# A change to a kernel

A Trainium2 kernel in Tile for eight cores. Each change is traced through the code before it is run; then its result is given, and at the end why.

## The inputs

From the reference program:

~~~python
kernel_name = 'mk_seq_postln_d1_jaxref_r8_65ff3b'
~~~

The reference program's inputs, by name, type and shape, before any split over the cores:

~~~text
L0_attn_hidden_states: bfloat16 [2, 1024, 128]
L0_attn_Wq: bfloat16 [128, 128]
L0_attn_bq: bfloat16 [128]
L0_attn_Wk: bfloat16 [128, 128]
L0_attn_bk: bfloat16 [128]
L0_attn_Wv: bfloat16 [128, 128]
L0_attn_bv: bfloat16 [128]
L0_ffn_ln1_g: bfloat16 [128]
L0_ffn_ln1_b: bfloat16 [128]
L0_ffn_ln2_g: bfloat16 [128]
L0_ffn_ln2_b: bfloat16 [128]
L0_ffn_wq: bfloat16 [128, 128]
L0_ffn_bq: bfloat16 [128]
L0_ffn_wk: bfloat16 [128, 128]
L0_ffn_bk: bfloat16 [128]
L0_ffn_wv: bfloat16 [128, 128]
L0_ffn_bv: bfloat16 [128]
L0_ffn_wo: bfloat16 [128, 128]
L0_ffn_bo: bfloat16 [128]
L0_ffn_gate_w: bfloat16 [128, 8]
L0_ffn_gate_b: bfloat16 [8]
L0_ffn_w1: bfloat16 [8, 128, 512]
L0_ffn_b1: bfloat16 [8, 512]
L0_ffn_w2: bfloat16 [8, 512, 128]
L0_ffn_b2: bfloat16 [8, 128]
~~~

## The kernel

This version passes the check below. Parts that the changes do not touch are left out, as marked.

~~~python
import contextlib
import math
import concourse.bass as bass
from concourse import mybir
BF = mybir.dt.bfloat16
F16 = mybir.dt.float16
F32 = mybir.dt.float32
I32 = mybir.dt.int32
U32 = mybir.dt.uint32
ACT = mybir.ActivationFunctionType
OP = mybir.AluOpType
AX = mybir.AxisListType
ENG = mybir.EngineType
EPS = 1e-5
SCALE = 1.0 / math.sqrt(8.0)
SHIFT2 = 50.0
FW = (130, 128)
ROWS, COVER = 2, 2
ACT_E = ((5, 6, 7), (1, 2, 4, 6, 7))
SUM_LO, SUM_HI = 1e-26, 1e30
GOOD = 8.0 * 128 * 64
def input_shard_spec():
    return {"L0_attn_hidden_states": ("core_a", None, None)}
def redo_with_row_max(tc, ins, out, w, j4, b4):
    nc = tc.nc
    ident, colb, xg = w["ident"], w["colb"], w["xg"]
    with (
        tc.sbuf_pool(name="r_const", bufs=1) as cp,
        tc.sbuf_pool(name="r_work", bufs=2) as wp,
        tc.psum_pool(name="r_S", bufs=1) as psS,
        tc.psum_pool(name="r_T", bufs=1) as psT,
        tc.psum_pool(name="r_M", bufs=2) as psM,
    ):
        f32 = lambda shape, name: cp.tile(shape, F32, name="r_" + name)
        tmp = lambda shape, name: wp.tile(shape, F32, tag=name, name="r_" + name)
        mm = lambda: psM.tile([128, 512], F32, tag="m", name="r_m")
        every = f32([128, 8, 256], "every")
        mine = f32([128, 256], "mine")
        fin_all = cp.tile([128, 8, 256], BF, name="r_finall")
        fin = cp.tile([128, 256], BF, name="r_fin")
        idf = f32([128, 128], "idf")
        nc.vector.tensor_copy(idf[:], ident[:])
# ... lines 43 to 69 left out
        nc.vector.tensor_tensor(out=dist[:], in0=dist[:], in1=dist[:], op=OP.mult)
        nc.vector.tensor_scalar(dist[:], dist[:], 1.5, None, op0=OP.is_gt)
        nc.vector.tensor_tensor(out=dist[:], in0=dist[:], in1=row[:], op=OP.mult)
        nc.vector.tensor_tensor(out=dist[:], in0=dist[:], in1=key[:], op=OP.mult)
        nc.vector.tensor_scalar(dist[:], dist[:], 0.5, -1e30, op0=OP.is_gt, op1=OP.mult)
        WT = cp.tile([128, 3, 128], BF, name="r_WT")
        XT = cp.tile([128, 1024], BF, name="r_XT")
        KT, V, Qm = f32([128, 1024], "KT"), f32([128, 8, 128], "V"), f32([128, 2, 16, 128], "Qm")
        pt = psT.tile([128, 2048], BF, tag="t", name="r_t")
# ... lines 79 to 83 left out
        pt = psT.tile([128, 2048], BF, tag="t", name="r_t")
# ... lines 85 to 87 left out
        def queries(t, wq, bias, src):
            p = mm()
            nc.tensor.matmul(p[:, 0:128], wq, src, start=True, stop=True)
            q = tmp([128, 128], "q")
            nc.vector.tensor_scalar(q[:], p[:, 0:128], bias, None, op0=OP.add)
            for h in range(16):
                nc.vector.tensor_scalar(Qm[:, t, h, :], q[:], hm[:, h : h + 1], None, op0=OP.mult)
        def attend(t, mask):
            o = tmp([128, 128], "o")
            for h in range(16):
                s = psS.tile([128, 1024], F32, tag="s", name="r_s")
# ... lines 99 to 101 left out
                sm = tmp([128, 1024], "sm")
                if mask is None:
                    nc.vector.tensor_scalar(sm[:], s[:], SCALE, None, op0=OP.mult)
                else:
                    nc.vector.tensor_scalar(sm[:], s[:], SCALE, None, op0=OP.mult)
                    nc.vector.tensor_tensor(
                        out=sm[:].rearrange("p (b k) -> p b k", k=64), in0=sm[:].rearrange("p (b k) -> p b k", k=64),
                        in1=mask.unsqueeze(2).broadcast_to([128, 16, 64]), op=OP.add,
                    )
                mx = tmp([128, 1], "mx")
                nc.vector.tensor_reduce(out=mx[:], in_=sm[:], op=OP.max, axis=AX.X)
                nc.vector.tensor_scalar(mx[:], mx[:], -1.0, None, op0=OP.mult)
                p = tmp([128, 1024], "p")
                total = tmp([128, 1], "total")
                nc.scalar.activation(p[:], sm[:], ACT.Exp, bias=mx[:])
                nc.vector.tensor_reduce(out=total[:], in_=p[:], op=OP.add, axis=AX.X)
                ptr = psT.tile([128, 1024], F32, tag="t", name="r_tf")
# ... lines 119 to 129 left out
                nc.vector.reciprocal(rec[:], total[:])
                nc.vector.tensor_scalar(o[:, h * 8 : h * 8 + 8], po[:, 0:8], rec[:], None, op0=OP.mult)
            return o
        def normalise(dst, y):
            st, mv, rs = tmp([128, 6], "st"), tmp([128, 2], "mv"), tmp([128, 1], "rs")
            nc.vector.bn_stats(st[:], y)
            nc.vector.bn_aggr(mv[:], st[:])
            nc.scalar.activation(rs[:], mv[:, 1:2], ACT.Ln, bias=eps[:])
            nc.scalar.activation(rs[:], rs[:], ACT.Exp, scale=-0.5)
            nc.vector.tensor_scalar(dst, y, mv[:, 0:1], rs[:], op0=OP.subtract, op1=OP.mult)
        def transposed(src):
            p = mm()
            nc.tensor.transpose(p[:, 0:128], src, idf[:])
            return p
        res = cp.tile([128, 2, 128], BF, name="r_res")
# ... lines 145 to 147 left out
        nc.vector.tensor_tensor(
            out=y[:], in0=res[:], in1=w["bvb"][:].unsqueeze(1).broadcast_to([128, 2, 128]), op=OP.add
        )
        x1 = f32([128, 2, 128], "x1")
# ... lines 152 to 154 left out
        for i in range(2):
            p = mm()
            sl = slice(i * 512, i * 512 + 512)
            nc.tensor.matmul(p[:], WT[:, 1, :], XT[:, sl], start=True, stop=True)
            nc.vector.tensor_scalar(KT[:, sl], p[:], vcol(1), None, op0=OP.add)
        for c in range(8):
            p = mm()
# ... lines 162 to 175 left out
        with tc.collective(
            replica_groups=[list(range(8))], shared_outs=[every[:], fin_all[:]], sems=2
        ) as cc:
            inc = cc.remote_dma_broadcast_einops(every[:], mine[:], remote_sem=cc.sems[0], repeat="R p f -> S p R f")
# ... lines 180 to 184 left out
            for i in range(2):
                p = mm()
                sl = slice(i * 512, i * 512 + 512)
                nc.tensor.matmul(p[:], wf[:, 1, :], keys[:, sl], start=True, stop=True)
                nc.vector.tensor_scalar(KT[:, sl], p[:], vcol(5), None, op0=OP.add)
            for c in range(8):
                p = mm()
                nc.tensor.matmul(p[:, 0:128], keys[:, c * 128 : c * 128 + 128], wf[:, 2, :], start=True, stop=True)
                nc.vector.tensor_copy(V[:, c, :], p[:, 0:128])
            bvc = f32([128, 128], "bvc")
            nc.vector.tensor_copy(bvc[:], vec[:, 8:9].broadcast_to([128, 128]))
            bo2 = f32([128, 128], "bo2")
            p = mm()
            nc.tensor.matmul(p[:, 0:128], bvc[:], wf[:, 3, :], start=True, stop=True)
            nc.vector.tensor_tensor(out=bo2[:], in0=p[:, 0:128], in1=w["bob"][:], op=OP.add)
            vtf, B1C, b2f = f32([32, 128], "vtf"), f32([128, 32], "B1C"), f32([8, 128], "b2f")
# ... lines 201 to 205 left out
            for t in range(2):
                o = attend(t, None)
                p = transposed(o[:])
                oT = tmp([128, 128], "oT")
# ... lines 210 to 223 left out
                ix = wp.tile([128, 8], U32, tag="ix", name="r_ix")
# ... lines 225 to 227 left out
                nc.vector.tensor_tensor(
                    out=oh[:], in0=w["iota"][:], in1=ix[:, 0:1].broadcast_to([128, 8]), op=OP.is_equal
                )
                p = transposed_rows = mm()
# ... lines 232 to 266 left out
def kernel(tc, ins, outs):
    out = outs[0]
    with tc.sbuf_pool(name="const", bufs=1) as cp:
        flag, kept = main_pass(tc, ins, out, cp)
        with tc.If(flag):
            redo_with_row_max(tc, ins, out, kept, kept["j4"], kept["b4"])
def main_pass(tc, ins, out, cp):
    nc = tc.nc
    A = lambda n: ins["L0_attn_" + n]
    Fn = lambda n: ins["L0_ffn_" + n]
    x2 = A("hidden_states")[0, :, :]
    AD = F16
# ... lines 279 to 284 left out
    ):
        spool = contextlib.ExitStack()
        psS = spool.enter_context(tc.psum_pool(name="psS", bufs=2))
        every = [cp.tile([128, 8, 128], AD, name=f"every{t}") for t in range(2)]
        fin_all = [cp.tile([128, 8, FW[t]], BF, name=f"fin{t}") for t in range(2)]
        mine = [cp.tile([128, 128], AD, name=f"mine{t}") for t in range(2)]
        fin = [cp.tile([128, FW[t]], BF, name=f"fmine{t}") for t in range(2)]
        xg = cp.tile([128, 8, 128], BF, name="xg")
        xsrc = x2.rearrange("(p c) f -> p c f", c=8)
        wqkv = cp.tile([128, 3, 128], BF, name="wqkv")
        colb = cp.tile([128, 9], BF, name="colb")
        col = lambda i, ap: nc.sync.dma_start(out=colb[:, i : i + 1], in_=ap[:].unsqueeze(1))
        ident = cp.tile([128, 128], BF, name="ident")
# ... lines 298 to 308 left out
        hm = cp.tile([128, 16], AD, name="hm")
# ... lines 310 to 319 left out
        warm = cp.tile([128, 512], BF, name="warm")
        nc.vector.memset(warm[:], 0.0)
        pid = nc.partition_id()
        pw = psS.tile([128, 1024], F32, tag="S", name="pw")
        def keep_pe(k, tile=pw, n=512):
            for _ in range(k):
                nc.tensor.matmul(tile[:, 0:n], warm[:, 0:128], warm[:, 0:n], start=True, stop=True)
        keep_pe(2)
        j4 = pid % 4
        b4 = (pid // 4) * 4
        xb = cp.tile([128, 2, 128], BF, name="xb")
        nc.sync.dma_start(out=xb[:, 0, :], in_=x2[bass.ds(j4 * 192 + 128, 128), :])
        bvb = cp.tile([128, 128], BF, name="bvb")
        nc.sync.dma_start(out=bvb[:], in_=A("bv")[:].unsqueeze(0).broadcast_to([128, 128]))
        nc.sync.dma_start(out=xb[0:64, 1, :], in_=x2[bass.ds(j4 * 192 + 256, 64), :])
        for g, base in enumerate((0, 960, 64, 896)):
# ... lines 336 to 342 left out
        w2x = cp.tile([128, 4, 128], BF, name="w2x")
# ... lines 344 to 350 left out
        bob = cp.tile([128, 128], BF, name="bob")
        nc.sync.dma_start(out=bob[:], in_=Fn("bo")[:].unsqueeze(0).broadcast_to([128, 128]))
        col(6, Fn("ln2_g"))
        col(7, Fn("ln2_b"))
        gw = cp.tile([128, 8], BF, name="gw")
        nc.sync.dma_start(out=gw[:], in_=Fn("gate_w")[:, :])
        gb = cp.tile([128, 8], BF, name="gb")
        nc.sync.dma_start(out=gb[:], in_=Fn("gate_b")[:].unsqueeze(0).broadcast_to([128, 8]))
        b2s = cp.tile([8, 128], BF, name="b2s")
        nc.sync.dma_start(out=b2s[:], in_=Fn("b2")[:, :])
        vt = cp.tile([32, 128], BF, name="vt")
        nc.sync.dma_start(out=vt[:], in_=Fn("b1").rearrange("e (c f) -> (e c) f", f=128))
        w1s = cp.tile([128, 8, 512], BF, name="w1s")
        w2s = cp.tile([128, 32, 128], BF, name="w2s")
        def load_experts():
            nc.vector.tensor_copy(w1s[:, 0, 0:1], mine[1][:, 0:1])
            nc.sync.dma_start(out=w1s[:], in_=Fn("w1").rearrange("e h f -> h e f"))
        def load_experts2():
            nc.vector.tensor_copy(w2s[:, 0, 0:1], every[0][:, 0, 0:1])
            nc.sync.dma_start(out=w2s[:], in_=Fn("w2").rearrange("e (c f) h -> f (e c) h", f=128))
        V1 = cp.tile([128, 11, 16, 9], BF, name="V1")
        V2 = cp.tile([128, 8, 16, 9], BF, name="V2")
# ... lines 373 to 375 left out
        hm4 = cp.tile([128, 4], F32, name="hm4")
        bqm = cp.tile([128, 4], F32, name="bqm")
        HM4 = cp.tile([128, 4, 128], AD, name="HM4")
        nc.vector.tensor_reduce(out=hm4[:], in_=hm[:].rearrange("p (r a) -> p a r", a=4), op=OP.add, axis=AX.X)
        nc.vector.tensor_copy(HM4[:], hm4[:].unsqueeze(2).broadcast_to([128, 4, 128]))
        VEC = cp.tile([128, 9], F32, name="VEC")
        nc.gpsimd.tensor_copy(VEC[:, 0:1], colb[:, 0:1])
        nc.gpsimd.tensor_tensor(out=bqm[:], in0=hm4[:], in1=colb[:, 0:1].broadcast_to([128, 4]), op=OP.mult)
        HM = cp.tile([128, 16, 128], AD, name="HM")
        for h in (8, 12, 0, 4):
            nc.gpsimd.tensor_copy(HM[:, h : h + 4, :], hm[:, h : h + 4].unsqueeze(2).broadcast_to([128, 4, 128]))
        bq1, _, g1, b1l, bq2, _, g2, b2l, _ = [VEC[:, i : i + 1] for i in range(9)]
        ones = cp.tile([128, 1], BF, name="ones")
        nc.gpsimd.memset(ones[:], 1.0)
        nc.gpsimd.memset(fin[0][:, 128:130], 0.0)
        iota = cp.tile([128, 8], U32, name="iota")
        nc.gpsimd.iota(iota[:], pattern=[[1, 8]], base=0, channel_multiplier=0)
        ident16 = cp.tile([128, 128], AD, name="ident16")
        nc.gpsimd.tensor_copy(ident16[:], ident[:])
        identf = cp.tile([128, 128], F32, name="identf")
        nc.gpsimd.tensor_copy(identf[:], ident[:])
        mhalf = cp.tile([128, 1], F32, name="mhalf")
        nc.gpsimd.memset(mhalf[:], -0.5)
        epst = cp.tile([128, 1], F32, name="epst")
        nc.gpsimd.memset(epst[:], EPS)
        WT = cp.tile([128, 3, 128], BF, name="WT")
        XT = cp.tile([128, 1088], BF, name="XT")
        KT = cp.tile([128, 1088], AD, name="KT")
        KC = cp.tile([128, 128], AD, name="KC")
        Qs = cp.tile([128, 256], AD, name="Qs")
        KW = cp.tile([128, 320], AD, name="KW")
        Qm4 = cp.tile([128, 4, 128], AD, name="Qm4")
        Qm = cp.tile([128, 2, 16, 128], AD, name="Qm")
        blk = lambda T: T[:, 64:1088].rearrange("p (b k) -> p b k", k=64)
        XTv = XT[:, 64:1088].rearrange("k (p c) -> k c p", c=8)
        pts = [
            psO.tile([128, 1024], BF, tag="O", name="pt0"),
            psO.tile([128, 1024], BF, tag="O", name="pt1"),
            psS.tile([128, 2048], BF, tag="S", name="pt2"),
            psM.tile([128, 1024], BF, tag="m", name="pt3"),
        ]
        ptw = psM.tile([128, 1024], BF, tag="m", name="ptw")
        def xtr(c):
            off = c % 2 * 128
            nc.tensor.transpose(pts[c // 2][:, off : off + 128], xg[:, c, :], ident[:])
        def unpack(g):
            copy = (nc.vector.tensor_copy, nc.scalar.copy)[g % 2]
            copy(XTv[:, 2 * g : 2 * g + 2, :], pts[g][:, 0:256].rearrange("k (c p) -> k c p", p=128))
        def wtr(i, tile, off):
            nc.tensor.transpose(tile[:, off : off + 128], wqkv[:, i, :], ident[:])
# ... lines 426 to 439 left out
        def mask_heads(dst, q, h0, h1):
            nc.vector.tensor_tensor(
                out=dst[:, h0:h1, :], in0=q.unsqueeze(1).broadcast_to([128, h1 - h0, 128]), in1=HM[:, h0:h1, :],
                op=OP.mult,
            )
        pkc = psM.tile([128, 512], F32, tag="m", name="pkc")
# ... lines 446 to 448 left out
        pqa = psO.tile([128, 512], F32, tag="O", name="pqa")
        nc.tensor.matmul(pqa[:, 0:128], WT[:, 0, :], qwin(128), start=True, stop=True)
        pq = psM.tile([128, 512], F32, tag="m", name="pq")
        nc.tensor.matmul(pq[:, 0:192], WT[:, 0, :], qwin(192), start=True, stop=True)
        pkw = psO.tile([128, 512], F32, tag="O", name="pkw")
# ... lines 454 to 460 left out
        nc.vector.scalar_tensor_tensor(
            out=Qm4[:, 2:4, :], in0=pq[:, 0:128].unsqueeze(1).broadcast_to([128, 2, 128]), scalar=bq1,
            in1=HM4[:, 2:4, :], op0=OP.add, op1=OP.mult,
        )
        nc.scalar.copy(KW[:], pkw[:, 0:320])
        nc.vector.tensor_scalar(Qs[:, 0:192], pq[:, 0:192], bq1, None, op0=OP.add)
        ptv = psM.tile([128, 1024], BF, tag="m", name="ptwv")
        nc.tensor.transpose(ptv[:, 0:128], wqkv[:, 2, :], ident[:])
# ... lines 469 to 471 left out
        def kfull(i):
            pk = psM.tile([128, 512], F32, tag="m", name="pkf")
            nc.tensor.matmul(pk[:], WT[:, 1, :], XT[:, 64 + i * 512 : i * 512 + 576], start=True, stop=True)
            nc.vector.tensor_copy(KT[:, 64 + i * 512 : i * 512 + 576], pk[:])
        r4 = lambda ap: ap.rearrange("p (c h d) -> p c h d", h=16, d=8)
        win = lambda T, blk0: T[:, bass.ds(j4 * 192 + 128 + 64 * blk0, 128)]
        def key_cols(T, c):
            if c < 8:
                return T[:, c * 128 : c * 128 + 128]
            return win(T, {8: 0, 9: 2, 10: 3}[c])
        def vproj(chunks, s0, pool, tag):
            n = len(chunks)
            pv = pool.tile([128, 512], F32, tag=tag, name="pv")
            for i, c in enumerate(chunks):
                nc.tensor.matmul(pv[:, i * 128 : i * 128 + 128], key_cols(XT, c), WT[:, 2, :], start=True, stop=True)
            return pv
        def vA():
            pv = vproj([0, 8, 9], 0, psM, "m")
            nc.vector.tensor_copy(V1[:, 0, :, 0:8], pv[:, 0:128].rearrange("p (h d) -> p h d", d=8))
            nc.vector.tensor_copy(V1[:, 8:10, :, 0:8], r4(pv[:, 128:384]))
        def qB():
            pq = psM.tile([128, 512], F32, tag="m", name="pqg")
            for i, (lo, hi, st) in enumerate(((0, 16, 15), (1, 15, 13))):
                nc.tensor.matmul(
                    pq[:, i * 32 : i * 32 + 32], WT[:, 0, :],
                    blk(XT).rearrange("k b (p c) -> k b p c", c=4)[:, lo:hi:st, :, bass.ds(j4, 1)], start=True, stop=True,
                )
            nc.vector.tensor_scalar(Qs[:, 192:256], pq[:, 0:64], bq1, None, op0=OP.add)
            mask_heads(Qm[:, 1], Qs[:, 128:256], 0, 8)
            mask_heads(Qm[:, 1], Qs[:, 128:256], 8, 16)
        def vB(chunks):
            pv = vproj(chunks, 0, psM, "m")
            if chunks[-1] == 10:
                nc.vector.tensor_copy(V1[64:128, 10, :, 0:8], pv[64:128, 384:512].rearrange("p (h d) -> p h d", d=8))
                chunks = chunks[:-1]
            n = len(chunks)
            nc.vector.tensor_copy(V1[:, chunks[0] : chunks[0] + n, :, 0:8], r4(pv[:, 0 : n * 128]))
        xbv = cp.tile([128, 2, 128], F32, name="xbv")
        def resid():
            nc.gpsimd.tensor_tensor(
                out=xbv[:], in0=xb[:], in1=bvb[:].unsqueeze(1).broadcast_to([128, 2, 128]), op=OP.add
            )
        def vecs():
            nc.gpsimd.tensor_copy(VEC[:, 1:9], colb[:, 1:9])
        chk = cp.tile([128, 4, 16], F32, name="chk")
        def safe_count():
            cl = wp.tile([128, 4, 16], F32, tag="cl", name="cl")
            nc.gpsimd.tensor_scalar(cl[:], chk[:], SUM_LO, SUM_HI, op0=OP.max, op1=OP.min)
            nc.vector.tensor_tensor(out=cl[:], in0=cl[:], in1=chk[:], op=OP.is_equal)
            with nc.allow_low_precision("a count up to 64"):
                nc.vector.tensor_reduce(out=fin[0][:, 128:129], in_=cl[:], op=OP.add, axis=AX.XY)
        def all_safe():
            pc = psM.tile([128, 512], F32, tag="m", name="pc")
            nc.tensor.matmul(pc[0:1, 0:8], ones[:], fin_all[0][:, :, 128], start=True, stop=True)
            tot = cp.tile([1, 1], F32, name="tot")
            nc.vector.tensor_reduce(out=tot[:], in_=pc[0:1, 0:8], op=OP.add, axis=AX.X)
            bad = cp.tile([1, 1], I32, name="bad")
            nc.vector.tensor_scalar(bad[:], tot[:], GOOD, None, op0=OP.not_equal)
            return nc.values_load(bad[:], min_val=0, max_val=1, skip_runtime_bounds_check_because="a comparison result")
        with tc.collective(
            replica_groups=[list(range(8))],
            shared_outs=[every[0][:], every[1][:], fin_all[0][:], fin_all[1][:]],
            sems=4,
        ) as cc:
            class Job:
                def __init__(self, pair, KQ, O, V, shift, fix, tot, sset):
                    self.pair, self.KQ, self.O, self.V = pair, KQ, O, V
                    self.shift, self.fix, self.tot, self.sset = shift, fix, tot, sset
                def S(self):
                    self.s = psS.tile([128, 1024], F32, tag="S", name="S")
                    self.pieces, calls = [], []
                    for k, unit in enumerate(self.pair):
                        off = 512 * k
                        for i, (vc, q0, nq, hs) in enumerate(unit):
                            n = len(hs) * nq
                            calls.append((i, k, vc, q0, nq, hs, off, n))
                            self.pieces.append((off, nq, vc, q0, hs))
                            off += n
                        self.width = off
                    for (i, k, vc, q0, nq, hs, off, n) in sorted(calls):
                        nc.tensor.matmul(
                            self.s[:, off : off + n], *self.KQ(vc, hs, q0, nq), start=True, stop=True,
                        )
                def E(self):
                    self.p = pp.tile([128, 1024], BF, tag="P", name="P")
                    w = self.width
                    nc.scalar.activation(self.p[:, 0:w], self.s[:, 0:w], ACT.Exp, bias=self.shift, scale=SCALE)
                def F(self):
                    return any([self.fix(self.p, off, nq, vc, hs) for (off, nq, vc, q0, hs) in self.pieces])
                def PV(self):
                    O, sset = self.O(), self.sset
                    for (off, nq, vc, q0, hs) in self.pieces:
                        if len(hs) == 16:
                            assert sset
                            for r in range(4):
                                nc.tensor.matmul(
                                    O[:, 16 + 4 * r : 20 + 4 * r, :], self.p[:, off + r * 128 : off + r * 128 + 128],
                                    V1[:, vc, 4 * r : 4 * r + 4, :], start=False, stop=(vc == 6), skip_group_check=True,
                                )
                            continue
                        for a, h in enumerate(hs):
                            n = sset.get(h, 0) + nq
                            first = not sset
                            sset[h] = n
                            nc.tensor.matmul(
                                O[q0 : q0 + nq, h, :], self.p[:, off + a * nq : off + (a + 1) * nq], self.V(vc, h),
                                start=first, stop=(n == self.tot), skip_group_check=True,
                            )
            def s1_jobs(t):
                u = []
                hsr = [list(range(4 * r, 4 * r + 4)) for r in range(4)]
                if t == 0:
                    for c in (0, 8, 9):
                        u += [[(c, 0, 128, hs)] for hs in hsr]
                    u = u[0:2] + u[4:12] + u[2:4]
                else:
                    u += [[(0, 0, 128, hs)] for hs in hsr]
                    u += [[(c, 64, 32, list(range(16)))] for c in (2, 3, 4, 5, 6)]
                    near = [[(9, 0, 64, hs), (10, 0, 64, hs)] for hs in hsr]
                    w = [[(1, 64, 48, hs), (7, 64, 64, hs)] for hs in hsr]
                    u += [w[0], near[0], w[1], near[1], w[2], near[2], w[3], near[3]]
                return [u[i : i + 2] for i in range(0, len(u), 2)]
            def fixA(P, off, nq, vc, hs):
                v = P[:, off : off + 512].rearrange("p (h q) -> p h q", h=4)
                if vc == 8:
                    nc.gpsimd.memset(v[0:64, :, 64:128], 0.0)
                elif vc == 9:
                    nc.gpsimd.memset(v[64:128, :, 0:64], 0.0)
                return vc >= 8
            def fixB(P, off, nq, vc, hs):
                if vc == 7:
                    v = P[:, off : off + 256].rearrange("p (h q) -> p h q", h=4)
                    nc.gpsimd.memset(v[:, :, 32:48], 0.0)
                return vc == 7
            nofix = lambda *a: False
            def rstd(var, name, scale=None, act=False):
                rs = wp.tile([128, 1], F32, tag="rs" + name, name="rs")
                if act:
                    nc.scalar.activation(rs[:], var, ACT.Ln, bias=epst[:])
                    nc.scalar.activation(rs[:], rs[:], ACT.Exp, scale=-0.5)
                    return rs
                ve = wp.tile([128, 1], F32, tag="ve" + name, name="ve")
                if scale is None:
                    nc.vector.tensor_scalar(ve[:], var, EPS, None, op0=OP.add)
                else:
                    nc.vector.tensor_scalar(ve[:], var, scale, EPS * EPS, op0=OP.mult, op1=OP.add)
                nc.gpsimd.tensor_tensor(out=rs[:], in0=ve[:], in1=mhalf[:], op=OP.pow)
                return rs
            def stats(y):
                st = wp.tile([128, 6], F32, tag="st", name="st")
                nc.vector.bn_stats(st[:], y)
                mv = wp.tile([128, 2], F32, tag="mv", name="mv")
                nc.vector.bn_aggr(mv[:], st[:])
                return mv[:, 0:1], mv[:, 1:2]
            def normed(O, k, dst):
                rec = wp.tile([128, 16], F32, tag="rec", name="rec")
                nc.vector.reciprocal(rec[:], O[:, 0:16, 8])
                nc.vector.tensor_tensor(
                    out=dst.rearrange("p (h d) -> p h d", d=8), in0=O[:, 0:16, 0:8],
                    in1=rec[:].unsqueeze(2).broadcast_to([128, 16, 8]), op=OP.mult,
                )
                nc.vector.tensor_copy(chk[:, k, :], O[:, 0:16, 8])
            og = cp.tile([128, 16, 9], F32, name="og")
            def take_diag():
                nc.vector.tensor_copy(og[:], OT["1", 1][:, 16:32, :])
            def add_diag():
                for a in range(4):
                    nc.tensor.matmul(
                        OT["1", 1][64:96, a:16:4, :], identf[:, 32 * a : 32 * a + 32],
                        og[:].rearrange("p (r a) d -> p r a d", a=4)[:, :, a, :], start=False, stop=False,
                        skip_group_check=True,
                    )
            x1 = cp.tile([128, 2, 128], F32, name="x1")
            Q2m = cp.tile([128, 2, 16, 128], AD, name="Q2m")
            K2T = cp.tile([128, 2, 512], AD, name="K2T")
            class Fin1:
                def __init__(self, t):
                    self.t = t
                def a(self, O):
                    t = self.t
                    self.y = y = wp.tile([128, 128], F32, tag="y", name="y")
                    normed(O, t, y[:])
                    nc.vector.tensor_tensor(out=y[:], in0=y[:], in1=xbv[:, t, :], op=OP.add)
                    self.m, self.v = stats(y[:])
                    rs = rstd(self.v, "a", 1.0 + EPS)
                    self.z = wp.tile([128, 128], AD, tag="z", name="z")
                    nc.vector.tensor_scalar(self.z[:], y[:], self.m, rs[:], op0=OP.subtract, op1=OP.mult)
                def b(self):
                    t = self.t
                    pz = psM.tile([128, 1024], AD, tag="m", name="pz")
                    nc.tensor.transpose(pz[:, 0:128], self.z[:], ident16[:])
                    nc.vector.tensor_scalar(mine[t][:], pz[:, 0:128], g1, b1l, op0=OP.mult, op1=OP.add)
                    inc = cc.remote_dma_broadcast_einops(
                        every[t][:], mine[t][:], remote_sem=cc.sems[t], repeat="R p f -> S p R f"
                    )
                    cc.wait_inc(cc.sems[t], inc, acquire=[every[t][:]])
                def c(self):
                    t = self.t
                    pq = psM.tile([128, 512], F32, tag="m", name="pq2")
                    nc.tensor.matmul(pq[:, 0:128], w2x[:, 0, :], mine[t][:], start=True, stop=True)
                    q2 = wp.tile([128, 128], AD, tag="q2", name="q2")
                    nc.vector.tensor_scalar(q2[:], pq[:, 0:128], bq2, None, op0=OP.add)
                    mask_heads(Q2m[:, t], q2[:], 0, 8)
                    mask_heads(Q2m[:, t], q2[:], 8, 16)
                def x1a(self):
                    self.rs1 = rstd(self.v, "b")
                def x1b(self):
                    nc.vector.tensor_scalar(
                        x1[:, self.t, :], self.y[:], self.m, self.rs1[:], op0=OP.subtract, op1=OP.mult
                    )
                def d(self):
                    t = self.t
                    pk = psM.tile([128, 512], F32, tag="m", name="pk3")
                    nc.tensor.matmul(pk[:], w2x[:, 1, :], every[t][:, bass.ds(b4, 4), :], start=True, stop=True)
                    nc.vector.tensor_copy(K2T[:, t, 0:128], pk[:, 0:128])
                    nc.vector.tensor_copy(K2T[:, t, 128:512], pk[:, 128:512])
                def e(self):
                    t = self.t
                    pv = psM.tile([128, 512], F32, tag="m", name="pv3")
                    for s in range(4):
                        nc.tensor.matmul(
                            pv[:, s * 128 : s * 128 + 128], every[t][:, bass.ds(b4 + s, 1), :], w2x[:, 2, :],
                            start=True, stop=True,
                        )
                    nc.vector.tensor_copy(V2[:, 4 * t : 4 * t + 4, :, 0:8], r4(pv[:]))
            bo2 = cp.tile([128, 128], F32, name="bo2")
            bvc = cp.tile([128, 128], BF, name="bvc")
            B1C = cp.tile([128, 32], F32, name="B1C")
            NB1 = cp.tile([128, 32], F32, name="NB1")
            B1b = cp.tile([128, 32], BF, name="B1b")
            bw = cp.tile([128, 8], AD, name="bw")
            b2f = [cp.tile([128, 128], AD, name=f"b2f{t}") for t in range(2)]
            esel = cp.tile([128, 8, 128], AD, name="esel")
            dvsel = [cp.tile([8, 1], F32, name=f"dvsel{t}") for t in range(2)]
            def expert_consts():
                for t in range(2):
                    nc.gpsimd.memset(b2f[t][:], 0.0)
                nc.gpsimd.tensor_copy(esel[:], ident16[:, 0:8].unsqueeze(2).broadcast_to([128, 8, 128]))
                for t in range(2):
                    nc.gpsimd.memset(dvsel[t][:], 1.0)
                    for e in ACT_E[t]:
                        nc.gpsimd.affine_select(
                            out=dvsel[t][:], in_=dvsel[t][:], compare_op=OP.not_equal, fill=0.0, base=-e,
                            pattern=[[0, 1]], channel_multiplier=1,
                        )
            def biases():
                pb = psM.tile([128, 512], F32, tag="m", name="pb")
                nc.gpsimd.tensor_copy(bvc[:], VEC[:, 8:9].broadcast_to([128, 128]))
                nc.tensor.matmul(pb[:, 0:128], bvc[:], w2x[:, 3, :], start=True, stop=True)
                nc.vector.tensor_tensor(out=bo2[:], in0=pb[:, 0:128], in1=bob[:], op=OP.add)
                pt = psM.tile([128, 1024], BF, tag="m", name="ptv")
                nc.tensor.transpose(pt[:, 0:32], vt[:], ident[0:32, 0:32])
                nc.vector.tensor_copy(B1C[:], pt[:, 0:32])
                nc.vector.tensor_scalar(NB1[:], B1C[:], -1.0, None, op0=OP.mult)
                nc.vector.tensor_copy(B1b[:], pt[:, 0:32])
            fold = {}
            def fold1(e):
                if e == 0:
                    fold["p"] = psM.tile([128, 512], F32, tag="m", name="pf")
                pf = fold["p"]
                for c in range(4):
                    i = e * 4 + c
                    nc.tensor.matmul(
                        pf[:, e : e + 1], w2s[:, i, :], B1b[:, i : i + 1], start=(c == 0), stop=(c == 3),
                    )
                if e == 7:
                    nc.vector.tensor_copy(bw[:], pf[:, 0:8])
            def fold2():
                pt = psM.tile([128, 1024], AD, tag="m", name="ptf")
                nc.tensor.transpose(pt[0:8, 0:128], bw[:], ident16[:])
                for t in range(2):
                    nc.vector.scalar_tensor_tensor(
                        out=b2f[t][0:8, :], in0=pt[0:8, 0:128], scalar=dvsel[t][:], in1=b2s[:], op0=OP.mult, op1=OP.add
                    )
            late = [None]
            class Tail:
                def __init__(self, t, exposed):
                    self.t, self.exposed = t, exposed
                    self.mids, self.pms, self.pys = {}, {}, {}
                def a(self, O):
                    t = self.t
                    self.on = wp.tile([128, 128], AD, tag="on", name="on")
                    normed(O, 2 + t, self.on[:])
                def pre(self):
                    self.x1b = wp.tile([128, 128], F32, tag="x1b", name="x1b")
                    nc.gpsimd.tensor_tensor(out=self.x1b[:], in0=x1[:, self.t, :], in1=bo2[:], op=OP.add)
                def b(self):
                    pz = psM.tile([128, 1024], AD, tag="m", name="pzo")
                    nc.tensor.transpose(pz[:, 0:128], self.on[:], ident16[:])
                    self.onT = wp.tile([128, 128], AD, tag="onT", name="onT")
                    nc.vector.tensor_copy(self.onT[:], pz[:, 0:128])
                def c(self):
                    po = psM.tile([128, 512], F32, tag="m", name="po")
                    nc.tensor.matmul(po[:, 0:128], self.onT[:], w2x[:, 3, :], start=True, stop=True)
                    self.x2t = wp.tile([128, 128], F32, tag="x2t", name="x2t")
                    nc.vector.tensor_tensor(out=self.x2t[:], in0=po[:, 0:128], in1=self.x1b[:], op=OP.add)
                    self.m, v = stats(self.x2t[:])
                    self.rs = rstd(v, "c", act=self.exposed)
                def c2(self):
                    m, rs = self.m, self.rs
                    self.z = wp.tile([128, 128], AD, tag="z2", name="z2")
                    nc.vector.tensor_scalar(self.z[:], self.x2t[:], m, rs[:], op0=OP.subtract, op1=OP.mult)
                    self.acc0 = wp.tile([128, 128], F32, tag="acc0", name="acc0")
                    nc.gpsimd.tensor_tensor(out=self.acc0[:], in0=self.x2t[:], in1=x1[:, self.t, :], op=OP.add)
                def d(self):
                    pz = psM.tile([128, 1024], AD, tag="m", name="pz2")
                    nc.tensor.transpose(pz[:, 0:128], self.z[:], ident16[:])
                    self.pz = pz
                    if not self.exposed:
                        self.d2()
                def d2(self):
                    self.h2 = wp.tile([128, 128], AD, tag="h2", name="h2")
                    nc.vector.tensor_scalar(self.h2[:], self.pz[:, 0:128], g2, b2l, op0=OP.mult, op1=OP.add)
                def gate(self):
                    pg = psM.tile([128, 512], F32, tag="m", name="pg")
                    nc.tensor.matmul(pg[:, 0:8], self.h2[:], gw[:], start=True, stop=True)
                    self.lgt = wp.tile([128, 8], F32, tag="lgt", name="lgt")
                    nc.vector.tensor_tensor(out=self.lgt[:], in0=pg[:, 0:8], in1=gb[:], op=OP.add)
                def ga(self):
                    self.mx = wp.tile([128, 8], F32, tag="mx", name="mx")
                    nc.vector.max(self.mx[:], self.lgt[:])
                def gb(self):
                    self.ix = wp.tile([128, 8], U32, tag="ix", name="ix")
                    nc.vector.max_index(self.ix[:], self.mx[:], self.lgt[:])
                def gc(self):
                    self.oh = wp.tile([128, 8], F32, tag="oh", name="oh")
                    nc.vector.tensor_tensor(
                        out=self.oh[:], in0=iota[:], in1=self.ix[:, 0:1].broadcast_to([128, 8]), op=OP.is_equal
                    )
                def ohb_(self):
                    self.ohb = wp.tile([128, 8], AD, tag="ohb", name="ohb")
                    nc.vector.tensor_copy(self.ohb[:], self.oh[:])
                def w1(self, e):
                    if late[0]:
                        pm = late[0].tile([128, 512], F32, tag="t", name="pmt")
                    else:
                        pm = psM.tile([128, 512], F32, tag="m", name="pm")
                    for f in range(4):
                        nc.tensor.matmul(
                            pm[:, f * 128 : f * 128 + 128], w1s[:, e, f * 128 : f * 128 + 128], self.h2[:],
                            start=True, stop=True,
                        )
                    self.pms[e] = pm
                def relu(self, e):
                    pm = self.pms[e]
                    mid = wp.tile([128, 512], AD, tag="mid", name="mid", bufs=4)
# ... lines 818 to 821 left out
                    else:
                        nc.vector.tensor_tensor(
                            out=mid[:].rearrange("p (c q) -> p c q", c=4),
                            in0=pm[:].rearrange("p (c q) -> p c q", c=4),
                            in1=NB1[:, e * 4 : e * 4 + 4].unsqueeze(2).broadcast_to([128, 4, 128]), op=OP.max,
                        )
                    self.mids[e] = mid
                def wr(self, e):
                    self.w1(e)
                    self.relu(e)
                def gate2(self):
                    pz = psM.tile([128, 1024], AD, tag="m", name="pz3")
                    nc.tensor.transpose(pz[0:8, 0:128], self.ohb[:], ident16[:])
                    self.ohT = wp.tile([8, 128], AD, tag="ohT", name="ohT")
                    nc.vector.tensor_copy(self.ohT[:], pz[0:8, 0:128])
                def gate3(self):
                    pbb = psO.tile([128, 512], F32, tag="O", name="pbb")
                    nc.tensor.matmul(pbb[:, 0:128], self.ohT[:], b2f[self.t][0:8, :], start=True, stop=True)
                    nc.vector.tensor_tensor(out=self.acc0[:], in0=pbb[:, 0:128], in1=self.acc0[:], op=OP.add)
                def w2(self, e):
                    mid = self.mids[e]
                    if late[0] and e % 2:
                        py = psM.tile([128, 512], F32, tag="m", name="py")
                    else:
                        py = psO.tile([128, 512], F32, tag="O", name="py")
                    if self.exposed:
                        nc.tensor.matmul(py[:, 0:128], esel[:, e, :], b2f[self.t][:], start=True, stop=False)
                    for f in range(4):
                        nc.tensor.matmul(
                            py[:, 0:128], mid[:, f * 128 : f * 128 + 128], w2s[:, e * 4 + f, :],
                            start=(not self.exposed and f == 0), stop=(f == 3),
                        )
                    self.pys[e] = py
                def acc(self, e):
                    nc.vector.scalar_tensor_tensor(
                        out=self.acc0[:], in0=self.pys[e][:, 0:128], scalar=self.oh[:, e : e + 1], in1=self.acc0[:],
                        op0=OP.mult, op1=OP.add,
                    )
                def wa(self, e):
                    self.w2(e)
                    self.acc(e)
                def fin1(self):
                    self.fin1a()
                    self.fin1b()
                def fin1a(self):
                    self.st = wp.tile([128, 6], F32, tag="st", name="st")
                    nc.vector.bn_stats(self.st[:], self.acc0[:])
                def fin1b(self):
                    mv = wp.tile([128, 2], F32, tag="mv", name="mv")
                    nc.vector.bn_aggr(mv[:], self.st[:])
                    self.m = mv[:, 0:1]
                    self.rs = rstd(mv[:, 1:2], "f", act=self.exposed)
                def fin2(self):
                    t = self.t
                    eng = nc.vector if self.exposed else nc.gpsimd
                    eng.tensor_scalar(
                        fin[t][:, 0:128], self.acc0[:], self.m, self.rs[:], op0=OP.subtract, op1=OP.mult
                    )
                    inc = cc.remote_dma_broadcast_einops(
                        fin_all[t][:], fin[t][:], remote_sem=cc.sems[2 + t], repeat="R p f -> S p R f"
                    )
                    cc.wait_inc(cc.sems[2 + t], inc, acquire=[fin_all[t][:]])
            OT = {}
            def O1(t):
                def get():
                    if ("1", t) not in OT:
                        OT["1", t] = psO.tile([128, 16 + 16 * t, 9], F32, tag="O", name=f"O1{t}")
                    return OT["1", t]
                return get
            def O2(t):
                def get():
                    if ("2", t) not in OT:
                        OT["2", t] = psO.tile([128, 16, 9], F32, tag="O", name=f"O2{t}")
                    return OT["2", t]
                return get
            def kq(K, Q):
                return lambda vc, hs, q0, nq: (K(vc, slice(0, 128)), Q[:, hs[0] : hs[0] + len(hs), q0 : q0 + nq])
            def kq_rows(K, Q):
                def get(vc, hs, q0, nq):
                    rows = slice(hs[0] * 8, hs[0] * 8 + 32)
                    return K(vc, rows), Q[rows, :, q0 : q0 + nq]
                return get
            def K1f(vc, rows):
                if vc == 0:
                    return KC[rows, :]
                if vc >= 8:
                    lo = {8: 0, 9: 128, 10: 192}[vc]
                    return KW[rows, lo : lo + 128]
                return KT[rows, vc * 128 : vc * 128 + 128]
            V1f = lambda vc, h: V1[:, vc, h, :]
            K2f = lambda vc, rows: K2T[rows, vc // 4, (vc % 4) * 128 : (vc % 4) * 128 + 128]
            V2f = lambda vc, h: V2[:, vc, h, :]
            jobs = []
            for t in range(2):
                ss = {}
                tot = 384 if t == 0 else 128 + 128 + 112
                jobs += [
                    Job(p, kq(K1f, Qm[:, t]), O1(t), V1f, 0.0, fixA if t == 0 else fixB, tot, ss) for p in s1_jobs(t)
                ]
            for j in jobs[0:ROWS]:
                j.KQ = kq_rows(K1f, Qm4)
            nA1 = 6
            n1 = len(jobs)
            s2 = []
            for t in range(2):
                ss = {}
                us = [[(vc, 0, 128, list(range(4 * r, 4 * r + 4)))] for vc in range(8) for r in range(4)]
                s2 += [
                    Job(us[i : i + 2], kq(K2f, Q2m[:, t]), O2(t), V2f, -SHIFT2, nofix, 1024, ss)
                    for i in range(0, 32, 2)
                ]
            jobs += s2[0:8] + s2[16 : 16 + COVER] + s2[8:16] + s2[16 + COVER :]
            n = len(jobs)
            nA2 = n1 + 16 + COVER
            f1 = [Fin1(t) for t in range(2)]
            tl = [Tail(0, False), Tail(1, True)]
            fill, pre = {}, {}
            before = lambda i, f: pre.setdefault(i, []).append(f)
            at = lambda i, f: fill.setdefault(i, []).append(f)
            at(0, qB)
            at(1, lambda: vB([1, 2, 3, 4]))
            at(2, lambda: vB([5, 6, 7, 10]))
            at(4, resid)
            at(n1 + 5, expert_consts)
            at(3, lambda: kfull(0))
            at(4, lambda: kfull(1))
            at(nA1, vecs)
            at(nA1 + 5, take_diag)
            before(nA1 + 7, add_diag)
            s = nA1 - 1
            at(s, lambda: f1[0].a(OT["1", 0]))
            at(s + 3, f1[0].b)
            at(s + 4, f1[0].c)
            at(s + 5, f1[0].x1a)
            at(s + 7, f1[0].x1b)
            before(s + 7, f1[0].d)
            at(s + 8, f1[0].e)
            at(s + 7, load_experts2)
            s = n1 - 1
            at(s, lambda: f1[1].a(OT["1", 1]))
            at(s + 3, f1[1].b)
            at(s + 4, f1[1].c)
            at(s + 6, f1[1].d)
            at(s + 7, f1[1].e)
            at(s + 3, load_experts)
            at(s + 5, f1[1].x1a)
            at(s + 8, f1[1].x1b)
            at(s + 9, biases)
            at(s + 10, tl[0].pre)
            at(s + 10, tl[1].pre)
            for e in range(8):
                at(s + 10 + e // 2, lambda e=e: fold1(e))
            at(s + 15, fold2)
            s = nA2 - 1
            t0 = tl[0]
            at(s, lambda: t0.a(OT["2", 0]))
            at(s + 1, t0.b)
            at(s + 2, t0.c)
            at(s + 2, t0.c2)
            before(s + 5, t0.d)
            for f in (t0.gate, t0.ga, t0.gb, t0.gc, t0.ohb_, lambda: t0.wr(0)):
                at(s + 5, f)
            at(s + 6, lambda: t0.wr(1))
            at(s + 7, t0.gate2)
            at(s + 7, lambda: t0.wa(0))
            at(s + 8, t0.gate3)
            at(s + 8, lambda: t0.wr(2))
            at(s + 9, lambda: t0.wa(1))
            at(s + 10, lambda: t0.wr(3))
            at(s + 11, lambda: t0.wa(2))
            at(s + 12, lambda: t0.wr(4))
            at(s + 13, lambda: t0.wa(3))
            jobs[0].S()
            jobs[0].E()
            jobs[1].S()
            jobs[1].E()
            pwo = psO.tile([128, 512], F32, tag="O", name="pwo")
            keep_pe(2, pwo)
            vA()
            keep_pe(1, pwo)
            pend = []
            for i in range(n):
                if i + 2 < n:
                    jobs[i + 2].S()
                    jobs[i + 2].E()
                for f in pre.get(i, []):
                    f()
                for j in pend:
                    j.PV()
                pend = []
                if jobs[i].F():
                    pend.append(jobs[i])
                else:
                    jobs[i].PV()
                for f in fill.get(i, []):
                    f()
            spool.close()
            mids = lambda b: out[b, 128:896, :].rearrange("(j p) f -> p j f", p=192)
            with tc.psum_pool(name="psT", bufs=4) as psT:
                t1 = tl[1]
                def keep_warm(k):
                    for _ in range(k):
                        pw = psT.tile([128, 512], F32, tag="t", name="pw")
                        nc.tensor.matmul(pw[:], warm[:, 0:128], warm[:], start=True, stop=True)
                late[0] = psT
                t1.a(OT["2", 1])
# ... lines 1028 to 1059 left out
                t1.relu(3)
                t1.wa(0)
                t1.wr(4)
                t1.wa(1)
                t1.wr(5)
                t1.wa(2)
                t1.wr(6)
                t0.fin2()
                t1.wa(3)
                t1.wr(7)
                for e in range(4, 8):
                    t1.wa(e)
                for b in range(2):
                    nc.sync.dma_start(out=mids(b)[0:128], in_=fin_all[0][:, 4 * b : 4 * b + 4, 0:128])
# ... lines 1074 to 1091 left out
~~~

## The check

Each version is built for the chip and then run in the instruction-level simulator with its race detector on. The run must end, and the outputs must be finite and agree with the reference within bounds. A version can fail by a data race, a semaphore race, a deadlock, NaN or inf, wrong values, a read of memory that it has not written, or a refusal by the build. The simulator fills memory that was never written with NaN and refuses most reads of bytes that still belong to an earlier tile. Tile gives a tile its slot at its first write; tiles of one tag take their slots in the order in which the code first writes them, while other ready work may be reordered; a deadlock over slots is found when the kernel is built.

## Change 1, to the kernel above

~~~diff
--- before.py
+++ after.py
@@ -15,7 +15,7 @@
 SCALE = 1.0 / math.sqrt(8.0)
 SHIFT2 = 50.0
 FW = (130, 128)
-ROWS, COVER = 2, 2
+ROWS, COVER = 2, 3
 ACT_E = ((5, 6, 7), (1, 2, 4, 6, 7))
 SUM_LO, SUM_HI = 1e-26, 1e30
 GOOD = 8.0 * 128 * 64
@@ -511,8 +511,10 @@
             nc.gpsimd.tensor_tensor(
                 out=xbv[:], in0=xb[:], in1=bvb[:].unsqueeze(1).broadcast_to([128, 2, 128]), op=OP.add
             )
+        bvc = cp.tile([128, 128], BF, name="bvc")
         def vecs():
             nc.gpsimd.tensor_copy(VEC[:, 1:9], colb[:, 1:9])
+            nc.gpsimd.tensor_copy(bvc[:], VEC[:, 8:9].broadcast_to([128, 128]))
         chk = cp.tile([128, 4, 16], F32, name="chk")
         def safe_count():
             cl = wp.tile([128, 4, 16], F32, tag="cl", name="cl")
@@ -534,6 +536,7 @@
             sems=4,
         ) as cc:
             class Job:
+                clear = None
                 def __init__(self, pair, KQ, O, V, shift, fix, tot, sset):
                     self.pair, self.KQ, self.O, self.V = pair, KQ, O, V
                     self.shift, self.fix, self.tot, self.sset = shift, fix, tot, sset
@@ -560,6 +563,9 @@
                     return any([self.fix(self.p, off, nq, vc, hs) for (off, nq, vc, q0, hs) in self.pieces])
                 def PV(self):
                     O, sset = self.O(), self.sset
+                    if self.clear is not None:
+                        nc.tensor.matmul(O[:], warm[:, 0:128], warm[:, 0:288], start=True, stop=False, skip_group_check=True)
+                        sset["zero"] = 0
                     for (off, nq, vc, q0, hs) in self.pieces:
                         if len(hs) == 16:
                             assert sset
@@ -585,11 +591,11 @@
                         u += [[(c, 0, 128, hs)] for hs in hsr]
                     u = u[0:2] + u[4:12] + u[2:4]
                 else:
-                    u += [[(0, 0, 128, hs)] for hs in hsr]
-                    u += [[(c, 64, 32, list(range(16)))] for c in (2, 3, 4, 5, 6)]
+                    g = [[(c, 64, 32, list(range(16)))] for c in (2, 3, 4, 5, 6)]
                     near = [[(9, 0, 64, hs), (10, 0, 64, hs)] for hs in hsr]
                     w = [[(1, 64, 48, hs), (7, 64, 64, hs)] for hs in hsr]
-                    u += [w[0], near[0], w[1], near[1], w[2], near[2], w[3], near[3]]
+                    c0 = [[(0, 0, 128, hs)] for hs in hsr]
+                    u += c0[0:2] + [near[0], w[0], near[1], w[1], near[2], w[2], near[3], w[3]] + g + c0[2:4]
                 return [u[i : i + 2] for i in range(0, len(u), 2)]
             def fixA(P, off, nq, vc, hs):
                 v = P[:, off : off + 512].rearrange("p (h q) -> p h q", h=4)
@@ -695,7 +701,6 @@
                         )
                     nc.vector.tensor_copy(V2[:, 4 * t : 4 * t + 4, :, 0:8], r4(pv[:]))
             bo2 = cp.tile([128, 128], F32, name="bo2")
-            bvc = cp.tile([128, 128], BF, name="bvc")
             B1C = cp.tile([128, 32], F32, name="B1C")
             NB1 = cp.tile([128, 32], F32, name="NB1")
             B1b = cp.tile([128, 32], BF, name="B1b")
@@ -716,7 +721,6 @@
                         )
             def biases():
                 pb = psM.tile([128, 512], F32, tag="m", name="pb")
-                nc.gpsimd.tensor_copy(bvc[:], VEC[:, 8:9].broadcast_to([128, 128]))
                 nc.tensor.matmul(pb[:, 0:128], bvc[:], w2x[:, 3, :], start=True, stop=True)
                 nc.vector.tensor_tensor(out=bo2[:], in0=pb[:, 0:128], in1=bob[:], op=OP.add)
                 pt = psM.tile([128, 1024], BF, tag="m", name="ptv")
@@ -918,6 +922,8 @@
                 jobs += [
                     Job(p, kq(K1f, Qm[:, t]), O1(t), V1f, 0.0, fixA if t == 0 else fixB, tot, ss) for p in s1_jobs(t)
                 ]
+                if t == 1:
+                    jobs[-9].clear = ss
             for j in jobs[0:ROWS]:
                 j.KQ = kq_rows(K1f, Qm4)
             nA1 = 6
@@ -942,12 +948,12 @@
             at(1, lambda: vB([1, 2, 3, 4]))
             at(2, lambda: vB([5, 6, 7, 10]))
             at(4, resid)
-            at(n1 + 5, expert_consts)
+            at(n1 + 9, expert_consts)
             at(3, lambda: kfull(0))
             at(4, lambda: kfull(1))
             at(nA1, vecs)
-            at(nA1 + 5, take_diag)
-            before(nA1 + 7, add_diag)
+            at(nA1 + 7, take_diag)
+            before(nA1 + 8, add_diag)
             s = nA1 - 1
             at(s, lambda: f1[0].a(OT["1", 0]))
             at(s + 3, f1[0].b)
@@ -990,7 +996,7 @@
             at(s + 10, lambda: t0.wr(3))
             at(s + 11, lambda: t0.wa(2))
             at(s + 12, lambda: t0.wr(4))
-            at(s + 13, lambda: t0.wa(3))
+            at(s + 12, lambda: t0.wa(3))
             jobs[0].S()
             jobs[0].E()
             jobs[1].S()
~~~

### Trace

1. The hunks, in order.
- `COVER` goes from 2 to 3: order of the second-stage jobs, `nA2`, every index built on it.
- `bvc` is allocated before the collective, and its GpSimd copy moves from `biases` into `vecs`; the old lines go.
- `Job.clear`, and in `PV` an added matmul `O[:]` from `warm[:, 0:128]`, `warm[:, 0:288]`, plus `sset["zero"] = 0`.
- `s1_jobs(1)` is reordered.
- `jobs[-9].clear = ss`.
- `expert_consts` moves from n1+5 to n1+9, `take_diag` from nA1+5 to nA1+7, `add_diag` from before nA1+7 to before nA1+8.
- `t0.wa(3)` moves from s+13 to s+12.

2. Counts. For t=0 `s1_jobs` has 12 units, so jobs 0 to 5, which agrees with `nA1 = 6`. For t=1 it has 2+8+5+2 = 17 units, so 9 jobs, 6 to 14, and n1 = 15. When t is 1 the list holds 15 jobs, so `jobs[-9]` is job 6, the first of its group. `ss` is an empty dict then, but the test is `is not None`, so the clear runs.

3. The new pairs are job 6 [c0_0, c0_1]; jobs 7 to 10 [near_r, w_r]; 11 [g2, g3]; 12 [g4, g5]; 13 [g6, c0_2]; 14 [c0_3]. Does Exp read unwritten PSUM? A `near` unit is 256+256 = 512 columns; a `w` unit is 4·48 + 4·64 = 448. With `near` first, the columns are 0 to 512 and 512 to 960, and `self.width` is 960. Had `w` stood first, columns 448 to 512 would be a hole. A `g` unit is 16·32 = 512, a `c0` unit 512. `off = 512 * k` and `w = self.width` close it.

4. Are the keys ready for the earlier `w` jobs? Job 7's `S` is issued at i=5. It reads `KW` (written before the loop) and `KT[:, 128:256]` and `KT[:, 896:1024]`. `kfull(0)` at fill 3 writes columns 64 to 576, `kfull(1)` at fill 4 writes 576 to 1088. Fill 4 precedes i=5 in the code, so Tile sees the writes before the reads. Job 6's `S` at i=4 reads `KC` only. `Qm[:, 1]` comes from `qB` at fill 0. `V1` chunks 1 to 7 and 10 come from fills 1 and 2; job 7's `PV` runs at i=8. Ready in every case. The lower half of `V1[:, 10]` lies in left-out lines, and its use is unaltered.

5. The clear matmul. `O` is [128, 32, 9], 288 fp32 columns, 1152 bytes, inside one 2 KiB bank and below the 512-column limit. The operands are bf16 in SBUF; `warm` is set by `nc.vector.memset(warm[:], 0.0)` and spans 512 columns. The output is three-dimensional and the moving operand two-dimensional, with equal counts of 288; the printed `pk[:]` from `every[t][:, bass.ds(b4, 4), :]` mixes dimensions the other way. It gives no proof for this direction, so a small doubt about the builder remains.

6. Is the accumulation right when heads 8 to 15 first receive partial rows? The PSUM page of the Trainium skill says a matmul without the first flag adds where the bit is set, and that bits act per quadrant and column. A 48-row write at row 64 would set the bits for rows 112 to 127 without data. Here the zero matmul writes all 128 rows and 288 columns with `start=True`, so every bit is set over zero data. `sset["zero"] = 0` makes `first = not sset` false for each later matmul, so nothing clears the bank again. All later terms add, whatever the order. Sums per head are 128+64+64+48+64 = 368, which is `tot`; heads 8 to 15 meet it in jobs 13 and 14. The extra key is no head number, so no count is disturbed.

7. Diagonal columns. Jobs 7 to 10 return true from `F`, so job 10's `PV` is issued at i=11 before job 11's. Jobs 11 to 14 hold no vc 7 and run at once. The `g` units end with vc 6 in job 13, at i=13. `take_diag` is nA1+7 = 13, a fill after that `PV`, so `og` holds all five chunks. `add_diag` is before 14, ahead of job 14's `PV`, and reads `og` after its copy. It adds to `O[64:96, a:16:4, :]`, whose heads 12 to 15 then gain the c0_3 term. `f1[1].a` at fill n1-1 = 14 follows both. The old indices 11 and before 13 would have been too early for this order; the new ones fit. VectorE's bank read and TensorE's next write share a tile, which Tile serialises.

8. `COVER` = 3. Second-stage order: 15 to 22 `s2[0:8]`, 23 to 25 `s2[16:19]`, 26 to 33 `s2[8:16]`, 34 to 46 the remaining 13. n = 47. Job 15's `S` at i=13 needs `f1[0].d`, before 12. Job 23's `S` at i=21 needs `Q2m[:, 1]` from fill 18. Job 25 is vc 1 with `K2T[:, 0]`, ready. Job 26's `S` at i=24 needs `f1[1].d` at fill 20, its `PV` needs `e` at fill 21. nA2 = 34, s = 33, and job 33 is indeed the last of t=0, so `t0.a` reads a finished `O2`.

9. Does a late fill fall off the loop? s+13 = 46 is still n-1, and the moved `wa(3)` sits at 45, after `wr(4)` in that list. `relu(3)` was at s+10 = 43. With `bufs=4`, `mid` 4 takes the slot of `mid` 0, last read by `wa(0)` at 40. No fill is lost and no cycle over `mid` appears.

10. Slots of tag "O". First writes run `O1[0]`, `pwo`, `O1[1]` at job 6 (now the clear), `O2[0]` at 15, `O2[1]` at 23, then `py` and `pbb` from 40. The sequence is the same; even with two slots, `py` takes the one that `t0.a` frees at 33, and nothing before `t0.a` needs `py`. The "P" tile depth is left out; deferral still covers four jobs in a row and any wait for a slot points back to an earlier `PV`, so no circle arises.

11. `bvc`. `vecs` at fill 6 writes `VEC[:, 1:9]`, then copies `VEC[:, 8:9]` to `bvc`, both on GpSimd, dependency tracked by Tile and within each core's own partitions. `biases` at fill 23 reads it. `biases` runs after it, so the bytes exist. The closure name is defined in `main_pass`, and the second definition is removed.

12. `expert_consts` at 24. `b2f` is next written and `dvsel` first read by `fold2` at s+15 = 29, and `esel` is first read by the second tail. It closes on that 29.

13. Semaphores. The broadcasts stay at fills 8 and 17, with their own `cc.sems[t]`. `attend` and the tail's left-out lines are not altered.

14. Weighing. No fault was found. The riskiest new access is the clear matmul with the partial-row writes after it; full coverage of 288 columns and `sset["zero"] = 0` close it. Next is `take_diag` against g6, closed by fill 13 after job 13's `PV`. What remains is the builder's view of the operand shapes and the unseen tail. The forecast is that it passes.

Verdict before the run: it passes the check (chance of passing: 88 in 100).

### Result

The version passed the check.

## Why change 1 passed

A near version read memory that it had not written, or went out of bounds:

~~~text
concourse.bass_interp.WorkerFailure: Worker process crashed during simulation: 1 (exit code 1), 2 (exit code 1), 3 (exit code 1), 4 (exit code 1), 5 (exit code 1), 6 (exit code 1), 7 (exit code 1), 8 (exit code 1)
Worker 1 raised RuntimeError: Attempt to read data for psum tensor S_402 (id: 27) accessed memory that's potentially conflicting with
- S_365 (line 544, id: 23)
(The other workers' errors are in this exception's `raised`, and on stderr.)
~~~

From that version to this one:

~~~diff
--- before.py
+++ after.py
@@ -596,5 +596,5 @@
                     w = [[(1, 64, 48, hs), (7, 64, 64, hs)] for hs in hsr]
                     c0 = [[(0, 0, 128, hs)] for hs in hsr]
-                    u += c0[0:2] + [w[0], near[0], w[1], near[1], w[2], near[2], w[3], near[3]] + g + c0[2:4]
+                    u += c0[0:2] + [near[0], w[0], near[1], w[1], near[2], w[2], near[3], w[3]] + g + c0[2:4]
                 return [u[i : i + 2] for i in range(0, len(u), 2)]
             def fixA(P, off, nq, vc, hs):
~~~

The new order of `s1_jobs(1)` could most easily have broken in the Exp read of `S`. `E` reads `self.s[:, 0:w]` with `w = self.width`, one contiguous range, while the second unit starts at `off = 512 * k`. A `w` unit fills 4·48 + 4·64 = 448 columns; a `near` unit fills 4·64 + 4·64 = 512.

In this version `near[r]` comes first: columns 0 to 512, then `w[r]` 512 to 960, width 960, no hole. In the near version `w[r]` came first: 0 to 448, then 512 to 1024, width 1024, so columns 448 to 512 were read though the job never wrote them. The message fits: a read of tile `S_402` meets bytes still held by the earlier `S_365`, since `psS` reuses slots of tag "S". The pair order is the only differing line; `S_402` must belong to such a job, since every other job's units fill the range that its `E` reads without a hole.

The passing kernel also put `w[0]` before `near[0]`, but after 4 + 5 = 9 units. The odd count made the pairs (g6, w0), (near0, w1), (near1, w2), (near2, w3), and near3 alone, so `w` was always second. Here `c0[0:2]` is even, so the listed order decides.

The added clear matmul covers all 288 columns of `O`, which lets 48- and 64-row pieces add safely.

On a chip. No chip run of this version is shown, and a pass in the simulator leaves that open.

The trace in hindsight. The forecast was right. Step 3 decided it: it computed 448 against 512 and named the hole that `w` first would leave, which is the near version's fault. Step 10 has one false detail: it puts the first write of `O1[0]` before that of `pwo`, but `keep_pe(2, pwo)` stands before the loop and `O1[0]` is first written by job 0's `PV` inside it. The change moves neither, so the step's conclusion stands. The result settles the doubt of step 5: the builder accepts a three-dimensional output of 288 elements with a two-dimensional moving operand. Step 10 assumed two slots for tag "O" and an unseen depth for tag "P", since the pools' lines are left out; the build's success shows no slot deadlock.

To carry over. When work units of unequal width are reordered and paired into fixed 512-column halves read as one range, recount each pair: only the second may be narrower than 512, and the parity of the units before it decides which is second.
